# A change to a kernel

A Trainium2 kernel in raw Bass. Each change is traced through the code before it is run; then its result is given, and at the end why.

## The inputs

The reference program's inputs, by name, type and shape:

~~~text
L0_attn_hidden_states: float32 [8, 512, 128]
L0_attn_norm_w: float32 [128]
L0_attn_in_proj_w: float32 [128, 5152]
L0_attn_conv_w: float32 [3072, 4]
L0_attn_conv_b: float32 [3072]
L0_attn_dt_bias: float32 [32]
L0_attn_A_log: float32 [32]
L0_attn_D: float32 [32]
L0_attn_gate_norm_w: float32 [2048]
L0_attn_out_proj_w: float32 [2048, 128]
L0_ffn_ln1_g: float32 [128]
L0_ffn_ln1_b: float32 [128]
L0_ffn_w1: float32 [512, 128]
L0_ffn_b1: float32 [512]
L0_ffn_ln2_g: float32 [512]
L0_ffn_ln2_b: float32 [512]
L0_ffn_w2: float32 [128, 512]
L0_ffn_b2: float32 [128]
~~~

## The kernel

This version passes the check below. Parts that the changes do not touch are left out, as marked.

~~~python
from contextlib import ExitStack
import numpy as np
import concourse.bass as bass
from concourse import mybir
F32 = mybir.dt.float32
F32R = mybir.dt.float32r
BF16 = mybir.dt.bfloat16
ALU = mybir.AluOpType
ACT = mybir.ActivationFunctionType
AX_X = mybir.AxisListType.X
P = 128
NB, S, DM = 8, 512, 128
H, HP, G, NS, KW = 32, 64, 8, 64, 4
DI = H * HP
CH = S // P
NCH = NB * CH
UNITS, R = G // 2, 4
SLOTS = UNITS * R
TILES = 10
CONVS = 6
HID = 512
HT = HID // P
# ... lines 23 to 25 left out
DPROJ = DT0 + H
PLAN = [[2], [3, 4], [1, 0], [5]]
TAPS = [[(2, 1), (2, 2), (2, 3)], [(3, 1), (3, 2), (4, 1), (3, 3), (4, 2), (4, 3)],
        [(1, 1), (0, 1), (1, 2), (1, 3), (0, 2), (0, 3)], [(5, 1), (5, 2), (5, 3)]]
CONV_ORDER = [(q, t) for q in range(UNITS) for r in range(R) for t in PLAN[r]]
NCONV = len(CONV_ORDER)
def tap_numbers():
    found, n = {}, 0
    for q in range(UNITS):
        for r in range(R):
            for t, shift in TAPS[r]:
                found[q, t, shift] = n
                n += 1
    return found
TAP = tap_numbers()
NTAP = len(TAP)
# ... lines 42 to 50 stand in the diff
XO_SLOT = LAG_OUT
def back(b, n, lag):
    m = n - lag
    while m < 0:
        b, m = b - 1, m + SLOTS
    if isinstance(b, int) and not 0 <= b < NB:
        return None
    return b, m
def following(b):
    return None if isinstance(b, int) and b + 1 >= NB else b + 1
def misc_plan():
    plan = []
    for q in range(UNITS):
        for r in range(R):
            n = 4 * q + r
            if r == 0:
# ... lines 67 to 81 left out
MISC = misc_plan()
# ... lines 83 to 95 left out
def build(nc, hid_in, norm_w, in_w, conv_w, conv_b, dt_bias, a_log, d_skip, gnorm_w, out_w,
          ln1_g, ln1_b, w1, b1, ln2_g, ln2_b, w2, b2, out):
    ctx = ExitStack()
    with ctx:
# ... lines 100 to 103 left out
        def sem(name):
            return ctx.enter_context(nc.semaphore(name))
# ... lines 106 to 113 left out
        w_out = sb("w_out", [P, SLOTS, DM])
# ... lines 115 to 123 left out
        w2x = sb("w2x", [P, HT, WCOL])
        fg1 = sb("fg1", [P, 1])
        fb1 = sb("fb1", [P, 2])
        b1p = sb("b1p", [P, HT])
        b1s = sb("b1s", [P, HT])
        b2row = sb("b2row", [P, DM])
        bias2 = sb("bias2", [P, DM])
        qdiag = sb("qdiag", [P, DM])
# ... lines 132 to 134 left out
        xn_dram = nc.dram_tensor("xn_scratch", (P, NCH, DM), F32, kind="Internal").ap()
        res_dram = nc.dram_tensor("residual_scratch", (P, NCH, DM), F32, kind="Internal").ap()
        x1_dram = nc.dram_tensor("x1_scratch", (P, NCH, DM), F32, kind="Internal").ap()
        xn_hi = sb("xn_hi", [P, 2, S], F32R)
        xn_lo = sb("xn_lo", [P, 2, S], F32R)
        xn_stage = sb("xn_stage", [P, CH, DM])
        r_stage = sb("r_stage", [P, CH, DM])
# ... lines 142 to 163 left out
        bank = [pb(f"bank{i}", [P, S]) for i in range(8)]
        proj_bank, bc_bank, misc_bank, y_bank, out_bank = bank[0:2], bank[2:4], bank[4:6], bank[6], bank[7]
        def x_bank(b):
            return bank[6] if b == 0 else bank[b % 2]
        def tile_bank(b, n, t):
            if isinstance(b, int) and b == 0 and n < R:
                return bank[FIRST_BANKS[CONV_ORDER.index((0, t))]]
# ... lines 171 to 177 left out
        xg = [t.rearrange("p (c d) -> p c d", d=DM) for t in quarter]
# ... lines 179 to 182 left out
        mean, var = mv_in[:, :, 0], mv_in[:, :, 1]
        var_eps, root, newton, r1, r2, r12, res_scale, res_bias = (stat[:, 256 + 32 * i:288 + 32 * i] for i in range(8))
        ones_p = stat[:, 512:640]
        da3 = work[:, 4096:5632].bitcast(BF16).rearrange("p (k b i) -> p k b i", k=3, b=NB)
        pr3 = raw_w[:, 2048:3584].bitcast(BF16).rearrange("p (k b i) -> p k b i", k=3, b=NB)
        xn_cm = (sq, rbs)
        w_dt = raw_w2[:, DT0 - 4096:DT0 - 4096 + H]
        prod = raw_w[:, 1024:2048]
        zeros = bt[:, 0, :]
        da_cols, pr_cols = (t[:, :].rearrange("p (c b i) -> p c b i", c=CH, b=NB) for t in (da_parts, pr_parts))
        w_loaded = [sem(f"w_loaded_{q}") for q in range(UNITS)]
        aux_loaded = sem("aux_loaded")
        w2_loaded = sem("w2_loaded")
        wo_loaded = sem("wo_loaded")
        small_loaded = sem("small_loaded")
        x_loaded = [sem(f"x_loaded_{i}") for i in range(4)]
# ... lines 199 to 204 stand in the diff
        wdt_done = sem("wdt_done")
        xn0_t = sem("xn0_t")
        in_stats = sem("in_stats")
        in_aggr = sem("in_aggr")
        rstep_v = sem("rstep_v")
        rstep_a = sem("rstep_a")
        xn_done = sem("xn_done")
        xn_t = sem("xn_t")
        xn_copied = sem("xn_copied")
        resid = sem("resid")
        w_norm = sem("w_norm")
        whi = sem("whi")
        wlo = sem("wlo")
        raw_parts = sem("raw_parts")
        raw_parts_v = sem("raw_parts_v")
        da_part = sem("da_part")
# ... lines 221 to 260 left out
        hstep = sem("hstep")
# ... lines 262 to 271 left out
        rbc_copied = sem("rbc_copied")
        normed = sem("normed")
        x1_done = sem("x1_done")
# ... lines 275 to 292 left out
        f_add = sem("f_add")
        f_mm2 = sem("f_mm2")
# ... lines 295 to 297 left out
        f_out = sem("f_out")
        f_stored = sem("f_stored")
# ... lines 300 to 324 left out
        def raw_t(i):
            return work[:, 1024 * i:1024 * i + 1024].rearrange("p (c d) -> p c d", d=DM)
        qw, qt = conv[:, 0:2, :], conv[:, 2:4, :]
        ones = xn_stage[:, 0, :]
        qs = xn_stage[:, 1, :]
        q_magic = qs[:, 40:41]
        free_h = w_hi[:, 0:UNITS - 1, :, :].rearrange("p q t d -> p (q t d)")
        fhi = [free_h[:, S * k:S * k + S] for k in (0, 1)]
        flo = [free_h[:, S * k:S * k + S] for k in (2, 3)]
        dt_flat = dt_all[:, :, :].rearrange("p c h -> p (c h)")
        homes = [chan[:, 1, :], chan[:, 2, :], dt_flat[:, 0:S], dt_flat[:, S:2 * S], cbs[:, 0, :], cbs[:, 1, :], gate[:, 0, :]]
        fx = [t.rearrange("p (c d) -> p c d", d=DM) for t in homes] + [r_stage[:, :, :]]
        fxn = [t.rearrange("p (c d) -> p c d", d=DM) for t in (chan[:, 5, :], xdt[:, 0, :])]
        g2row, b2beta = chan[:, 3, :], chan[:, 4, :]
        fsq = [[xdt[:, 1, :], xdt[:, 2, :]], [chan[:, 3, :]] * 2, [chan[:, 4, :]] * 2, [cdec[:, 0, :]] * 2]
        fge = lm[:, :, :, :].rearrange("p (k a) b s -> p k (a b) s", k=2)
        fst = xn_stage[:, 2:4, :].rearrange("p c d -> p (c d)")
        bn_x = fst[:, 0:6 * CH].rearrange("p (c k) -> p c k", k=6)
# ... lines 343 to 352 stand in the diff
        def reach(eng, s, value):
            if value > 0:
                eng.wait_ge(s, value)
        def item(i):
            return 0 <= i < NB
        def tile_sources(q):
            found = []
            bsrc = raw_w2[:, P * q:P * q + P]
            csrc = raw_w2[:, G * NS + P * q:G * NS + P * q + P]
            found.append((0, (bsrc, lambda w: w[:, q, 0, :])))
            found.append((1, (csrc, lambda w: w[:, q, 1, :])))
            for t0, at in ((2, X0), (CONVS, Z0)):
                src = raw_w[:, at + 512 * q:at + 512 * q + 512].rearrange("p (a r d) -> p r a d", a=2, r=R)
                found.append((t0, (src, lambda w, t0=t0: w[:, q, t0:t0 + R, :].rearrange("p r (a d) -> p r a d", a=2))))
            return found
        NSMALL = 2 + 2 * UNITS * 2 + 4 + 4
        def conv_of(b, ci):
            return (sq, rbs)[ci - 4][:, :] if b == 0 and ci in (4, 5) else conv[:, ci % 4, :]
# ... lines 371 to 376 left out
        def _(sp):
# ... lines 378 to 385 left out
            with nc.allow_non_contiguous_dma(reason="small parameters"):
# ... lines 387 to 389 left out
                for a in range(2):
                    half = slice(HP * a, HP * a + HP)
                    for q in range(UNITS):
                        sp.dma_start(cw[half, q, 2:CONVS, :],
                                     conv_w[0:DI].rearrange("(q a r p) k -> q a p r k", q=UNITS, a=2, r=R)[q, a]).then_inc(small_loaded, 16)
                        sp.dma_start(cb_bias[half, q, 2:CONVS],
                                     conv_b[0:DI].rearrange("(q a r p) -> q a p r", q=UNITS, a=2, r=R)[q, a]).then_inc(small_loaded, 16)
                for t, at in ((0, DI), (1, DI + G * NS)):
                    sp.dma_start(cw[:, :, t, :], conv_w[at:at + G * NS].rearrange("(q p) k -> p q k", p=P)).then_inc(small_loaded, 16)
                    sp.dma_start(cb_bias[:, :, t], conv_b[at:at + G * NS].rearrange("(q p) -> p q", p=P)).then_inc(small_loaded, 16)
# ... lines 400 to 412 left out
            with nc.allow_non_contiguous_dma(reason="small parameters"):
                for a in range(2):
                    half = slice(HP * a, HP * a + HP)
                    for q in range(UNITS):
                        sp.dma_start(gnw[half, R * q:R * q + R],
                                     gnorm_w.rearrange("(q a r p) -> q a p r", q=UNITS, a=2, r=R)[q, a]).then_inc(aux_loaded, 16)
                        sp.dma_start(dskip[half, R * q:R * q + R],
# ... lines 420 to 441 left out
            def batch(b):
# ... lines 443 to 446 left out
                if not (isinstance(b, int) and b == 0):
                    sp.wait_ge(x1_done, b)
# ... lines 449 to 456 left out
            sp.dma_start(qw[:, 0, :].rearrange("p (t d) -> p t d", d=DM), w1.rearrange("(t p) d -> p t d", p=P)).then_inc(q_load, 16)
            sp.dma_start(qw[:, 1, :], w2).then_inc(q_load, 16)
            sp.dma_start(b2row[:, :], b2.rearrange("(o h) -> o h", o=1).broadcast_to([P, DM])).then_inc(b2_load, 16)
            def load(i):
                sp.dma_start(fx[i], x1_dram[:, CH * i:CH * i + CH, :]).then_inc(f_loaded[i], 16)
            sp.wait_ge(cdec_done, NB * SLOTS - R)
            sp.wait_ge(skipped, NB * SLOTS - 7)
            load(0)
            load(1)
            sp.wait_ge(skipped, NB * SLOTS - 6)
            sp.dma_start(g2row, ln2_g.rearrange("(o h) -> o h", o=1).broadcast_to([P, HID])).then_inc(rows_load, 16)
            sp.wait_ge(skipped, NB * SLOTS - 5)
            sp.dma_start(b2beta, ln2_b.rearrange("(o h) -> o h", o=1).broadcast_to([P, HID])).then_inc(rows_load, 16)
            sp.wait_ge(xdt_done, 2 * CH * NB * SLOTS)
            load(2)
            load(3)
            sp.wait_ge(m_done, NB * SLOTS)
            load(4)
# ... lines 475 to 484 stand in the diff
            gp.memset(neghalf[:, :], -0.5).then_inc(consts, 1)
            gp.memset(eps_c[:, :], EPS).then_inc(consts, 1)
            gp.memset(zeros, 0.0).then_inc(consts, 1)
            gp.memset(blockones[:, :], 0.0).then_inc(consts, 1)
            gp.wait_ge(consts, 5)
            i4 = ident4[:, :].rearrange("p (c i) -> p c i", c=CH)
            gp.affine_select(out=i4, in_=i4, compare_op=ALU.not_equal, fill=1.0, base=0,
                             pattern=[[0, CH], [-1, P]], channel_multiplier=1).then_inc(ident_done, 1)
            gp.wait_ge(ident_done, 1)
            for a in range(2):
                gp.memset(blockones[HP * a:HP * a + HP, a:a + 1], 1.0).then_inc(consts, 1)
                gp.wait_ge(consts, 6 + a)
            gp.memset(sel[:, :, :], 0.0).then_inc(consts, 1)
            gp.wait_ge(consts, 8)
            def select_rows(k, q):
                part = sel[32 * k:32 * k + 32, :, :].rearrange("k (q r) (a c) -> k q r a c", r=R, a=2)
# ... lines 501 to 517 left out
            def slot(b, n):
# ... lines 519 to 528 left out
                def normalise():
                    if back(b, n, LAG_NORM) is None:
                        return
                    bb, m = back(b, n, LAG_NORM)
                    if b == NB and m >= LATE_M:
                        return
                    v = m // R
                    after(gp, rbc_copied, UNITS, bb, v)
                    after(gp, sq_done, SLOTS, bb, m)
                    gp.tensor_tensor(gated[:, v % 2, m % R, :], gated[:, v % 2, m % R, :], rbs[:, :], ALU.mult).then_inc(normed, 1)
                def decay_product():
                    if back(b, n, LAG_M) is None:
                        return
                    bb, m = back(b, n, LAG_M)
                    mq, mr = divmod(m, R)
                    after(gp, cb_copied, 2 * UNITS, bb, 2 * mq + 1)
                    after(gp, xw_done, NXW * SLOTS, bb, NXW * (m + 1) - 1)
                    gp.tensor_tensor(lm[:, mr, :, :], lm[:, mr, :, :], cbs[:, :, :], ALU.mult).then_inc(m_done, 1)
                def square_sum():
                    if yy is None or yy[1] % R == 0:
                        return
                    bb, m = yy
                    after(gp, sq_done, SLOTS, bb, m)
                    after(gp, ssum_step, 3 * UNITS, bb, 3 * (m // R) + m % R - 2)
                    gp.tensor_tensor(ssum[:, m // R % 2, :], ssum[:, m // R % 2, :], sq[:, :], ALU.add).then_inc(ssum_step, 1)
                def root():
                    if back(b, n, LAG_VAR) is None:
                        return
                    bb, m = back(b, n, LAG_VAR)
                    v = m // R
                    after(gp, var_copied, UNITS, bb, v)
                    after(gp, rexp_done, UNITS, bb, v - 1)
# ... lines 561 to 568 stand in the diff
                    square_sum()
                    decay_product()
                else:
                    normalise()
                    decay_product()
                    square_sum()
            def row_root(i):
                if not item(i):
                    return
                gp.wait_ge(f_xaggr, CH * i + CH)
                gp.tensor_tensor(ve_x, mv_x[:, :, 1], eps_c[:, 0:CH], ALU.add).then_inc(f_xeps, 1)
                gp.wait_ge(f_xeps, i + 1)
                reach(gp, f_xn, CH * i)
                gp.tensor_tensor(r_x, ve_x, neghalf[:, 0:CH], ALU.pow).then_inc(f_xr, 1)
            def hidden_root(i):
                if not item(i):
                    return
                gp.wait_ge(f_y, 2 * i + 2)
                reach(gp, f_out, CH * i)
                gp.tensor_tensor(r_h, ve_h, neghalf[:, 0:CH], ALU.pow).then_inc(f_hr, 1)
            def add_bias(i):
# ... lines 590 to 593 left out
                gp.tensor_tensor(fx[i], fx[i], bias2[:, :].unsqueeze(1).broadcast_to([P, CH, DM]), ALU.add).then_inc(f_xb, 1)
            def add_squares(i):
                if not item(i):
                    return
                total = fsq[0][i % 2]
                gp.wait_ge(f_add_v, i + 1)
                for t in range(2, HT):
                    gp.wait_ge(f_sq, HT * i + t + 1)
                    reach(gp, f_add, (HT - 2) * i + t - 2)
                    gp.tensor_tensor(total, total, fsq[t][0], ALU.add).then_inc(f_add, 1)
# ... lines 604 to 624 left out
        def _(act):
# ... lines 626 to 630 left out
            def raw_copy(b):
# ... lines 632 to 634 left out
                act.activation(xn_cm[b % 2][:, :], bank[b % 2][:, :], ACT.Copy).then_inc(xn_copied, 1)
            def scale_weights(q):
                act.wait_ge(w_loaded[q], 16)
                for at in (X0, Z0):
                    src = raw_w[:, at + 512 * q:at + 512 * q + 512]
# ... lines 640 to 644 left out
            def start_tile(k):
# ... lines 646 to 650 left out
                act.activation(conv_of(0, k), bank[FIRST_BANKS[k]][:, :], ACT.Identity,
# ... lines 652 to 664 left out
            act.activation(xn_hi[:, 0, :], bank[6][:, :], ACT.Copy).then_inc(hi_done, 1)
# ... lines 666 to 691 left out
            for h in range(2):
                act.wait_ge(pr_t, 4 * h + 4)
                act.activation(da3[:, 0, 4 * h:4 * h + 4, 1:P], bank[2 + h][:, :].rearrange("p (b i) -> p b i", i=P)[:, :, 1:P],
# ... lines 695 to 710 left out
            def slot(b, n):
# ... lines 712 to 714 left out
                def weigh():
# ... lines 716 to 722 left out
                    for c in range(CH - 1):
                        for a in range(2):
                            half = slice(HP * a, HP * a + HP)
                            act.activation(xw[:, mr % 2, c, half], xdt[:, mr, P * c + HP * a:P * c + HP * a + HP], ACT.Copy,
# ... lines 727 to 736 left out
                def activate(k):
# ... lines 738 to 748 left out
                    elif t == 1:
# ... lines 750 to 753 left out
                def scale_x():
# ... lines 755 to 759 left out
                    for c in range(CH):
                        for a in range(2):
                            at = P * c + HP * a
                            head = 8 * (m // R) + 4 * a + r
                            dt_h = dt_all[:, bass.ds(bb * CH + c, 1), head:head + 1].rearrange("p c h -> p (c h)")
                            act.activation(xdt[:, r, at:at + HP], misc_of("xt", n)[:, at:at + HP], ACT.Copy, scale=dt_h).then_inc(xdt_done, 1)
# ... lines 766 to 817 left out
                def copy_factor():
# ... lines 819 to 827 left out
                    act.activation(rbs[:, :], misc_of("rbc", n), ACT.Copy).then_inc(rbc_copied, 1)
# ... lines 829 to 837 left out
                elif r == 1:
# ... lines 839 to 848 left out
                elif r == 2:
# ... lines 850 to 865 left out
            def gelu(i, t):
                act.wait_ge(f_mm1, HT * i + t + 1)
                if t == 0:
                    act.wait_ge(y_ready, NB * SLOTS - (2 if i == 0 else 0))
                    act.wait_ge(q_b1s, 1)
                    reach(act, f_mm2, i - 1)
                act.activation(fge[:, i % 2, t, :], h_bank[t % 2][:, :], ACT.Gelu, scale=qs[:, 12:13],
                               bias=b1s[:, t:t + 1]).then_inc(f_gelu, 1)
            def hidden_square(i, t):
                act.wait_ge(f_gelu, HT * i + t + 1)
                if t == 0:
                    act.wait_ge(skipped, NB * SLOTS - R)
                    act.wait_ge(q_rows, 2)
                    reach(act, f_mm2, i - 1)
                elif t == 1:
                    reach(act, f_add_v, i)
                else:
                    reach(act, f_add, (HT - 2) * (i - 1) + t - 1)
                act.activation(fsq[t][i % 2], fge[:, i % 2, t, :], ACT.Square).then_inc(f_sq, 1)
            def high_rows(i):
                if not item(i):
                    return
                act.wait_ge(f_t, i + 1)
                reach(act, f_mm1, HT * (i - 1))
                act.activation(fhi[i % 2], bank[0][:, :], ACT.Copy, scale=fg1[:, :]).then_inc(f_hi, 1)
            def step(i):
                gelu(i, 0)
                gelu(i, 1)
                high_rows(i + 1)
# ... lines 895 to 910 left out
            for k in range(SLOTS):
                act.activation(w_out[:, k, :], w_out[:, k, :], ACT.Copy, scale=gnw[:, k:k + 1]).then_inc(wo_scaled, 1)
            for n in range(R + 1, SLOTS):
                slot(0, n)
            for b in range(1, NB - 1):
                for n in range(SLOTS):
                    slot(b, n)
            for n in range(SLOTS):
                slot(NB - 1, n)
            for n in range(SLOTS):
                slot(NB, n)
                if n == 1:
                    act.wait_ge(q_load, 32)
                    for k in range(2):
                        act.activation(qt[:, k, :], qw[:, k, :], ACT.Abs, accum_out=qs[:, k:k + 1]).then_inc(q_abs, 1)
                if n == 4:
# ... lines 927 to 939 stand in the diff
                    act.wait_ge(q_t, 2)
                    act.activation(w2x[:, :, 0:DM], bank[3][:, :].rearrange("p (t d) -> p t d", d=DM), ACT.Copy).then_inc(q_copied, 1)
        @block.vector
        def _(dve):
            V = nc.vector
            V.memset(ones_p, 1.0).then_inc(ones_done, 1)
            V.memset(da3[:, :, :, 0:1].rearrange("p k b i -> p (k b) i"), 0.0)
            for i in range(4):
                dve.wait_ge(x_loaded[i], 16)
                for c in range(8):
                    V.bn_stats(bn_in[:, 8 * i + c, :], xg[i][:, c, :]).then_inc(in_stats, 1)
                dve.wait_ge(in_stats, 8 * i + 8)
                for c in range(8):
                    V.bn_aggr(mv_in[:, 8 * i + c, :], bn_in[:, 8 * i + c, :]).then_inc(in_aggr, 1)
            dve.wait_ge(in_aggr, NCH)
            step = 0
# ... lines 956 to 960 left out
            for k, r in enumerate((r1, r2)):
# ... lines 962 to 968 left out
                if k == 0:
                    dve.wait_ge(col_sum, 1)
                    V.scalar_tensor_tensor(out=w_dt, in0=bank[7][:, 0:H], scalar=-1.0 / DM, in1=w_dt,
# ... lines 972 to 979 left out
            def normalise_input(first, last):
                for k in range(first, last):
# ... lines 982 to 986 left out
            V.tensor_tensor(xn_lo[:, 0, :], bank[6][:, :], xn_hi[:, 0, :].bitcast(F32), ALU.subtract).then_inc(lo_done, 1)
# ... lines 988 to 1002 left out
            def slot(b, n):
# ... lines 1004 to 1022 left out
                def taps(first, last):
                    if real:
                        for t, shift in TAPS[r][first:last]:
                            conv_tap(t, shift)
                def state_step(c):
# ... lines 1028 to 1031 left out
                    if c == 0:
                        after(dve, s_ready, SLOTS, bb, m)
                        after(dve, y_ready, SLOTS, bb, m - 2)
                        V.tensor_copy(hpk[:, m % 2, 0, :], sbank[:, 0:NS]).then_inc(hstep, 1)
                    else:
                        after(dve, hstep, 3 * SLOTS, bb, 3 * m + c - 1)
                        V.scalar_tensor_tensor(out=hpk[:, m % 2, c, :], in0=hpk[:, m % 2, c - 1, :],
                                               scalar=pend[:, m % R, c:c + 1], in1=sbank[:, NS * c:NS * c + NS],
                                               op0=ALU.mult, op1=ALU.add).then_inc(hstep, 1)
# ... lines 1041 to 1059 left out
                def output_rows():
# ... lines 1061 to 1066 left out
                    V.tensor_tensor(xs, out_bank[:, :].rearrange("p (c d) -> p c d", d=DM), xs, ALU.add).then_inc(x1_done, 1)
# ... lines 1068 to 1082 left out
                elif r == 1:
# ... lines 1084 to 1092 left out
                elif r == 2:
# ... lines 1094 to 1112 left out
                if b == NB and n >= LATE_M + LAG_NORM - SLOTS and back(b, n, LAG_NORM) is not None:
                    bb, m = back(b, n, LAG_NORM)
                    v = m // R
                    after(dve, rbc_copied, UNITS, bb, v)
# ... lines 1117 to 1124 left out
            for k in range(2):
                dve.wait_ge(dt_mm, 4 * k + 4)
                V.tensor_tensor(raw3[:, 16 * k:16 * k + 16, :], bank[2 + k][:, :].rearrange("p (c h) -> p c h", h=H),
# ... lines 1128 to 1150 left out
            for h in range(2):
                dve.wait_ge(da_part, h + 1)
                V.tensor_tensor(rest[0][:, 4 * h:4 * h + 4, :], bank[2 + h][:, :].rearrange("p (b i) -> p b i", i=P),
                                da3[:, 0, 4 * h:4 * h + 4, :], ALU.subtract).then_inc(da_rest, 1)
                for b in range(4 * h, 4 * h + 4):
                    V.tensor_tensor_scan(prod[:, P * b:P * b + P], bank[2 + h][:, P * (b % 4):P * (b % 4) + P], zeros[:, :], 1.0,
# ... lines 1157 to 1167 left out
            def row_stats(i):
# ... lines 1169 to 1172 left out
                else:
                    dve.wait_ge(x1_done, NB)
                reach(dve, f_xn, CH * i)
                for c in range(CH + 1):
                    if c > 0:
                        dve.wait_ge(f_xstats, CH * i + c)
                    if c < CH:
                        V.bn_stats(bn_x[:, c, :], fx[i][:, c, :]).then_inc(f_xstats, 1)
                    if c > 0:
                        V.bn_aggr(mv_x[:, c - 1, :], bn_x[:, c - 1, :]).then_inc(f_xaggr, 1)
            def row_normalise(i):
                if not item(i):
                    return
                dve.wait_ge(f_xr, i + 1)
                reach(dve, f_t, i - 1)
                if i == 0:
                    dve.wait_ge(skipped, NB * SLOTS - R)
                if i == 1:
                    dve.wait_ge(y_ready, NB * SLOTS - 3)
                for c in range(CH):
                    V.tensor_scalar(fxn[i % 2][:, c, :], fx[i][:, c, :], mv_x[:, c, 0:1], r_x[:, c:c + 1],
                                    ALU.subtract, ALU.mult).then_inc(f_xn, 1)
            def low_rows(i):
                if not item(i):
                    return
                dve.wait_ge(f_hi, i + 1)
                reach(dve, f_mm1, HT * (i - 1))
                V.scalar_tensor_tensor(out=flo[i % 2], in0=bank[0][:, :], scalar=fg1[:, :], in1=fhi[i % 2].bitcast(F32),
                                       op0=ALU.mult, op1=ALU.subtract).then_inc(f_lo, 1)
# ... lines 1202 to 1208 stand in the diff
                V.tensor_tensor(ms_h, ms_h, ms_h, ALU.mult).then_inc(f_ms, 1)
                dve.wait_ge(f_ms, 3 * i + 3)
                for h in range(2):
                    reach(dve, f_hr, i)
                    V.scalar_tensor_tensor(out=ve_h[:, 2 * h:2 * h + 2].unsqueeze(2), in0=squares(i, h), scalar=HID * EPS,
                                           in1=ms_h[:, 2 * h:2 * h + 2].unsqueeze(2), op0=ALU.add, op1=ALU.subtract).then_inc(f_y, 1)
            def results(i):
                if not item(i):
                    return
                dve.wait_ge(f_hr, i + 1)
# ... lines 1219 to 1224 stand in the diff
                if not item(i):
                    return
                dve.wait_ge(f_sq, HT * i + 2)
                V.tensor_tensor(fsq[0][i % 2], fsq[0][i % 2], fsq[1][0], ALU.add).then_inc(f_add_v, 1)
            def step(i):
                hidden_variance(i - 2)
                row_stats(i + 2)
                results(i - 2)
                low_rows(i + 1)
                row_normalise(i + 2)
                first_squares(i)
            for n in range(R, SLOTS):
                if n == R + 2:
                    dve.wait_ge(pr_moved, MOVES)
                slot(0, n)
            for b in range(1, NB - 1):
                for n in range(SLOTS):
                    slot(b, n)
            qn = 0
            q_mean, q_scale, q_inv, q_neg, q_gain, q_sum = (qs[:, 4 + 4 * k:6 + 4 * k] for k in (0, 1, 2, 4, 5, 6))
# ... lines 1245 to 1254 left out
            def quantise_first():
                dve.wait_ge(q_tot, 1)
                qchain(V.tensor_scalar(q_mean, bank[0][:, 0:2], 1.0 / (HID * DM), EPS, ALU.mult, ALU.max))
# ... lines 1258 to 1268 left out
            def hidden_bias():
                dve.wait_ge(q_b1, 1)
                V.scalar_tensor_tensor(out=b1s[:, :].unsqueeze(2), in0=bank[3][:, 0:2 * HT].rearrange("p (t k) -> p t k", k=2)[:, :, 0:1],
                                       scalar=q_inv[:, 0:1], in1=b1p[:, :].unsqueeze(2), op0=ALU.mult, op1=ALU.add).then_inc(q_b1s, 1)
            def centre_second():
                dve.wait_ge(q_acc, 2)
                V.memset(w2x[:, :, DM:WCOL], float(HID) ** -0.5)
                qchain(V.tensor_scalar(q_neg, qs[:, 16:18], -1.0 / HID, None, ALU.mult))
                qchain(V.tensor_scalar(q_gain, q_inv, float(HID) ** 0.5, None, ALU.mult))
                V.tensor_scalar(qw[:, 1, :], qw[:, 1, :], q_neg[:, 0:1], q_gain[:, 1:2], ALU.add, ALU.mult).then_inc(q_w2, 1)
                qchain(V.tensor_tensor(q_sum, qs[:, 16:18], q_inv, ALU.mult))
                V.tensor_scalar(qdiag[:, :], ident, q_sum[:, 1:2], None, ALU.mult).then_inc(q_diag, 1)
            for n in range(SLOTS):
                slot(NB - 1, n)
            for n in range(SLOTS):
                slot(NB, n)
                if n == 0:
                    V.memset(ones, 1.0).then_inc(q_ones, 1)
                    V.memset(q_magic, -MAGIC).then_inc(q_ones, 1)
                if n == 1:
                    row_stats(0)
                if n == 3:
                    quantise_first()
                if n == 4:
                    row_normalise(0)
                    row_stats(1)
# ... lines 1295 to 1304 stand in the diff
                    dve.wait_ge(b2_load, 16)
                    V.tensor_tensor(bias2[:, :], bank[4][:, 0:DM], b2row[:, :], ALU.add).then_inc(q_bias2, 1)
                for i in DVE_STEPS.get(n, ()):
                    step(i)
        @block.tensor
        def _(pe):
            MM, TR = nc.tensor.matmul, nc.tensor.transpose
            pe.wait_ge(ident_done, 1)
            def transpose_xn(src, dst):
                for c in range(CH):
                    last = TR(dst[:, P * c:P * c + P], src[:, c, :], ident)
                last.then_inc(xnt_ready, 1)
            def dt_products(b):
                pe.wait_ge(xn_copied, b + 1)
                pe.wait_ge(wdt_done, 1)
                for c in range(CH):
                    at = H * (CH * (b % 4) + c)
                    last = MM(bank[2 + b // 4][:, at:at + H], xn_cm[b % 2][:, P * c:P * c + P], w_dt, start=True, stop=True)
                last.then_inc(dt_mm, 1)
            def misc_free(b, n, kind, k=0):
                at = misc_position(kind, n, k)
                bb = b
                while True:
                    at -= 2
                    if at < 0:
                        at, bb = at + len(MISC), bb - 1
                        if isinstance(bb, int) and bb < 0:
                            return
                    pn, pkind, lag, pk = MISC[at]
# ... lines 1334 to 1342 left out
                elif pkind == "bt":
                    after(pe, bt_copied, UNITS, wb, wm // R)
                elif pkind == "xt":
                    xdt_there(pe, wb, wm)
                elif pkind == "s":
                    after(pe, hstep, 3 * SLOTS, wb, 3 * wm + 2)
                elif pkind == "var":
                    after(pe, var_copied, UNITS, wb, wm // R)
                elif pkind == "rbc":
                    after(pe, rbc_copied, UNITS, wb, wm // R)
# ... lines 1353 to 1368 left out
            def project(b, n, t, who):
# ... lines 1370 to 1381 left out
                MM(out_b, wh, hi, start=True, stop=False)
                MM(out_b, wh, lo, start=False, stop=False)
                MM(out_b, wl, hi, start=False, stop=True).then_inc(z_ready if t == "z" else proj_ready, 1)
            def spread(bb, m, k):
# ... lines 1386 to 1398 left out
                MM(bc_bank[i % 2][:, :].rearrange("p (c i) -> p c i", c=CH), sel[:, m, first:first + P],
                   (pr_cols if k == 2 else da_cols)[:, :, bb, :], start=True, stop=True).then_inc(bc_ready, 1)
            def slot(b, n):
# ... lines 1402 to 1408 left out
                def transposes():
# ... lines 1410 to 1415 left out
                    for c in range(CH):
                        last = TR(misc_of("xt", n)[:, P * c:P * c + P], chan[:, chan_of(mq, 2 + mr), P * c:P * c + P], ident)
                    last.then_inc(xt_ready, 1)
# ... lines 1419 to 1422 left out
                def states():
# ... lines 1424 to 1430 left out
                    for c in range(CH - 1):
                        for a in range(2):
                            half = slice(HP * a, HP * a + HP)
                            last = MM(misc_of("s", n)[half, NS * c:NS * c + NS], bt[:, c, half], xw[:, m % 2, c, half],
                                      start=True, stop=True)
                    last.then_inc(s_ready, 1)
                def out_product():
# ... lines 1438 to 1444 left out
                    if m == 0:
                        after(pe, x1_done, 1, bb, -1)
                        pe.wait_ge(wo_scaled, SLOTS)
                    for c in range(CH):
                        tok = slice(P * c, P * c + P)
                        last = MM(out_bank[:, tok], gated[:, (m // R) % 2, m % R, tok], w_out[:, m, :],
                                  start=(m == 0 and c == 0), stop=(m == SLOTS - 1 and c == CH - 1))
                    last.then_inc(out_step, 1)
# ... lines 1453 to 1455 left out
                def y_within():
# ... lines 1457 to 1462 left out
                    for c in range(CH):
                        tok = slice(P * c, P * c + P)
                        for a in range(2):
                            half = slice(HP * a, HP * a + HP)
                            MM(y_bank[half, tok], xdt[:, mr, P * c + HP * a:P * c + HP * a + HP], lm[:, mr, a, tok],
                               start=(c == 0), stop=False)
                def y_states():
# ... lines 1470 to 1473 left out
                    after(pe, hstep, 3 * SLOTS, bb, 3 * m + 2)
                    after(pe, cdec_done, SLOTS, bb, m)
                    for c in range(1, CH):
                        tok = slice(P * c, P * c + P)
                        for a in range(2):
                            half = slice(HP * a, HP * a + HP)
                            last = MM(y_bank[half, tok], hpk[half, m % 2, c - 1, :], cdec[half, mr, tok], start=False, stop=(c == CH - 1))
                    last.then_inc(y_ready, 1)
                def variance():
# ... lines 1483 to 1488 left out
                    for c in range(CH):
                        last = MM(misc_of("var", n)[:, 2 * c:2 * c + 2], ssum[:, v % 2, P * c:P * c + P], blockones[:, :], start=True, stop=True)
                    last.then_inc(var_ready, 1)
                def b_transposes():
# ... lines 1493 to 1495 left out
                    for c in range(CH):
                        last = TR(misc_of("bt", n)[:, P * c:P * c + P], chan[:, 0, P * c:P * c + P], ident)
                    last.then_inc(bt_ready, 1)
# ... lines 1499 to 1501 left out
                def cb_products():
# ... lines 1503 to 1509 left out
                    for c in range(CH):
                        tok = slice(P * c, P * c + P)
                        for a in range(2):
                            half = slice(HP * a, HP * a + HP)
                            last = MM(misc_of("cb", n, a)[:, tok], chan[half, 0, tok], chan[half, chan_of(v, 1), tok],
                                      start=True, stop=True)
                            if c == CH - 1:
                                last.then_inc(cb_ready, 1)
                def factor_transposes():
# ... lines 1519 to 1524 left out
                    for c in range(CH):
                        last = TR(misc_of("rbc", n)[:, P * c:P * c + P], rexp[:, 2 * c:2 * c + 2, :].rearrange("p a d -> p (a d)"), ident)
                    last.then_inc(rbc_ready, 1)
# ... lines 1528 to 1545 left out
                elif r == 1:
# ... lines 1547 to 1557 left out
                elif r == 2:
# ... lines 1559 to 1579 left out
            def first_product(i, t):
# ... lines 1581 to 1583 left out
                reach(pe, f_gelu, HT * i + t - 1)
# ... lines 1585 to 1588 left out
                MM(h_bank[t % 2][:, :], w, fhi[i % 2], start=True, stop=False)
                MM(h_bank[t % 2][:, :], w, flo[i % 2], start=False, stop=True).then_inc(f_mm1, 1)
            def row_transposes(i):
                if not item(i):
                    return
                pe.wait_ge(f_xn, CH * i + CH)
                reach(pe, f_lo, i)
                if i == 0:
                    pe.wait_ge(q_step, 1)
                for c in range(CH):
                    last = TR(bank[0][:, P * c:P * c + P], fxn[i % 2][:, c, :], ident)
                last.then_inc(f_t, 1)
            def second_product(i, c):
                if not item(i):
                    return
                half = c // 2
                if c == 0:
# ... lines 1606 to 1612 stand in the diff
                        pe.wait_ge(skipped, NB * SLOTS)
                    elif k == 2:
                        pe.wait_ge(q_bias2, 1)
                at = WCOL * (c % 2)
# ... lines 1617 to 1623 stand in the diff
                    return
# ... lines 1625 to 1631 stand in the diff
                row_transposes(i + 1)
                second_product(i - 1, 0)
                first_product(i, 2)
                second_product(i - 1, 1)
                first_product(i, 3)
# ... lines 1637 to 1642 stand in the diff
                    pe.wait_ge(xn_copied, b - 1)
                for c in range(CH):
                    last = TR(bank[b % 2][:, P * c:P * c + P], xg[b // 2][:, CH * (b % 2) + c, :], ident)
                last.then_inc(xn_t, 1)
            raw_transposes(0)
            raw_transposes(1)
            pe.wait_ge(w_norm, 1)
            pe.wait_ge(ones_done, 1)
            MM(bank[7][:, 0:H], ones_p, w_dt, start=True, stop=True).then_inc(col_sum, 1)
            for b in range(2, NB):
                raw_transposes(b)
                dt_products(b - 2)
                if b == 6:
                    pe.wait_ge(xn_done, CH)
                    for c in range(CH):
                        last = TR(bank[6][:, P * c:P * c + P], raw_t(0)[:, c, :], ident)
                    last.then_inc(xn0_t, 1)
# ... lines 1660 to 1667 left out
            for b in range(NB):
                last = TR(bank[2 + b // 4][:, P * (b % 4):P * (b % 4) + P], wk[4][:, P * b:P * b + P], ident).then_inc(pr_t, 1)
# ... lines 1670 to 1679 left out
            for n in range(SLOTS):
                slot(NB, n)
                if n == 2:
# ... lines 1683 to 1685 left out
                    MM(bank[0][:, 0:2], ones, qs[:, 0:2], start=True, stop=True).then_inc(q_tot, 1)
                if n == 4:
                    pe.wait_ge(q_one, 1)
                    pe.wait_ge(cdec_done, NB * SLOTS)
                    for t in range(HT):
                        last = TR(bank[2][:, P * t:P * t + P], qt[:, 0, P * t:P * t + P], ident)
                    last.then_inc(q_t, 1)
                if n == 5:
                    pe.wait_ge(q_copied, 1)
                    for t in range(HT):
                        last = MM(bank[3][:, 2 * t:2 * t + 2], w1q[:, P * t:P * t + P].bitcast(F32), fb1[:, :], start=True, stop=True)
                    last.then_inc(q_b1, 1)
                if n == 6:
                    row_transposes(0)
                for i in PE_STEPS.get(n, ()):
                    step(i)
                if n == 6:
                    pe.wait_ge(q_w2, 1)
                    pe.wait_ge(q_b1s, 1)
                    for t in range(HT):
                        last = TR(bank[3][:, P * t:P * t + P], qw[:, 1, P * t:P * t + P], ident)
                    last.then_inc(q_t, 1)
# ... lines 1708 to 1713 stand in the diff
        "L0_ffn_b2"]
def kernel(**inputs):
    import concourse.bacc as _bacc
    from concourse.bass_utils import run_bass_kernel_spmd as _run
    nc = _bacc.Bacc("TRN2", target_bir_lowering=False, num_devices=1)
    arrays, args = {}, []
    for name in _INS:
        a = np.ascontiguousarray(inputs[name])
        arrays[f"in_{name}"] = a
        args.append(nc.dram_tensor(f"in_{name}", a.shape, mybir.dt.from_np(a.dtype), kind="ExternalInput").ap())
    out = nc.dram_tensor("out_tokens", (NB, S, DM), F32, kind="ExternalOutput").ap()
    build(nc, *args, out)
    r = _run(nc, [arrays], core_ids=[0])
    return r.results[0]["out_tokens"]
~~~

## The check

Each version is built for the chip and then run in the instruction-level simulator with its race detector on. The run must end, and the outputs must be finite and agree with the reference within bounds. A version can fail by a data race, a semaphore race, a deadlock, NaN or inf, wrong values, a read of memory that it has not written, or a refusal by the build. The simulator fills memory that was never written with NaN and refuses most reads of bytes that still belong to an earlier tile.

## Change 1, to the kernel above

~~~diff
--- before.py
+++ after.py
@@ -42,9 +42,10 @@
 LAG_SSD, LAG_M, LAG_STATE, LAG_Y, LAG_SUM, LAG_VAR, LAG_FACTOR, LAG_NORM, LAG_OUT = 4, 5, 6, 7, 8, 12, 13, 14, 15
 NXW = 2 * (CH - 1)
 LATE_M = SLOTS - 8
-PE_STEPS = {6: (0,), 8: (1,), 10: (2,), 14: (3,), 15: (4, 5, 6, 7, 8)}
+PE_STEPS = {6: (0,), 8: (1,), 10: (2,), 14: (3,), 15: (4, 5, 6, 7)}
 ACT_STEPS = {7: (0,), 8: (1,), 13: (2,), 14: (3,), 15: (4, 5, 6, 7)}
 DVE_STEPS = {7: (0,), 8: (1,), 13: (2,), 14: (3,), 15: (4, 5, 6, 7, 8, 9)}
+RESULT_BANKS = [3, 6, 4] * 3 + [7, 5, 3, 6, 4, 7, 5]
 POOL_STEPS = {7: (0,), 8: (1,), 13: (2,), 14: (3,), 15: (4, 5, 6, 7, 8, 9)}
 WCOL = DM + 2
 XN_SLOT = 7
@@ -199,6 +200,8 @@
         consts = sem("consts")
         ident_done = sem("ident_done")
         sel_done = sem("sel_done")
+        f_tail = sem("f_tail")
+        gelu_there = sem("gelu_there")
         ones_done = sem("ones_done")
         warm = sem("warm")
         col_sum = sem("col_sum")
@@ -343,10 +346,12 @@
         mv_x = fst[:, 32:32 + 2 * CH].rearrange("p (c k) -> p c k", k=2)
         ve_x, r_x = fst[:, 48:48 + CH], fst[:, 64:64 + CH]
         ms_h, ve_h, r_h = fst[:, 128:128 + CH], fst[:, 144:144 + CH], fst[:, 160:160 + CH]
-        h_bank, res_bank = (bank[1], bank[2]), (bank[3], bank[6], bank[4])
+        h_bank = (bank[1], bank[2])
         def result_bank(i, half):
-            return res_bank[(2 * i + half) % 3]
+            return bank[RESULT_BANKS[2 * i + half]]
         def sums(i, half):
+            if i == NB - 1:
+                return result_bank(i, half)[:, 2 * WCOL + 4:2 * WCOL + 8].rearrange("p (c k) -> p c k", k=2)[:, :, 0:1]
             return result_bank(i, half)[:, 0:2 * WCOL].rearrange("p (c k) -> p c k", k=WCOL)[:, :, DM:DM + 1]
         def squares(i, half):
             return result_bank(i, half)[:, 2 * WCOL:2 * WCOL + 4].rearrange("p (c k) -> p c k", k=2)[:, :, 0:1]
@@ -475,10 +480,14 @@
             load(5)
             sp.wait_ge(gated_done, NB * SLOTS - 3)
             load(6)
-            for i in range(NB):
+            for i in range(NB - 1):
                 sp.wait_ge(f_out, CH * i + CH)
                 sp.dma_start(out[i].rearrange("(c p) d -> p c d", p=P), fx[i]).then_inc(f_stored, 16)
-            sp.wait_ge(f_stored, 16 * NB)
+            for h in range(2):
+                sp.wait_ge(f_out, CH * (NB - 1) + 2 * h + 2)
+                sp.dma_start(out[NB - 1].rearrange("(c p) d -> p c d", p=P)[:, 2 * h:2 * h + 2, :],
+                             fx[NB - 1][:, 2 * h:2 * h + 2, :]).then_inc(f_stored, 16)
+            sp.wait_ge(f_stored, 16 * (NB + 1))
         @block.gpsimd
         def _(gp):
             gp.memset(ident4[:, :], 0.0).then_inc(consts, 1)
@@ -561,8 +570,12 @@
                     gp.tensor_tensor(rtok[:, :], vtok[:, :], neghalf[:, 0:2 * CH], ALU.pow).then_inc(rstd_done, 1)
                 gate_product()
                 if r == 0:
-                    decay_product()
-                    normalise()
+                    if b == NB:
+                        normalise()
+                        decay_product()
+                    else:
+                        decay_product()
+                        normalise()
                     root()
                 elif r == 3:
                     normalise()
@@ -927,13 +940,14 @@
                     act.wait_ge(q_t, 1)
                     act.wait_ge(q_ones, 2)
                     act.activation(w1q[:, :], bank[2][:, :], ACT.Identity, bias=q_magic).then_inc(q_copied, 1)
+                if n == 5:
+                    act.activation(qs[:, 42:43], q_magic, ACT.Gelu).then_inc(gelu_there, 1)
                 if n == 6:
+                    high_rows(0)
                     for k in range(2):
                         act.wait_ge(q_rows, k + 1)
                         act.activation(qw[:, 0, :], (qw[:, 1, :], qt[:, 1, :])[k], ACT.Copy, accum_out=qs[:, 16 + k:17 + k]).then_inc(q_acc, 1)
                         act.wait_ge(q_acc, k + 1)
-                if n == 7:
-                    high_rows(0)
                 for i in ACT_STEPS.get(n, ()):
                     step(i)
                 if n == 7:
@@ -1202,7 +1216,10 @@
             def hidden_variance(i):
                 if not item(i):
                     return
-                dve.wait_ge(f_mm2, i + 1)
+                if i < NB - 1:
+                    dve.wait_ge(f_mm2, i + 1)
+                else:
+                    dve.wait_ge(f_tail, 1)
                 for h in range(2):
                     V.tensor_copy(ms_h[:, 2 * h:2 * h + 2].unsqueeze(2), sums(i, h)).then_inc(f_ms, 1)
                 dve.wait_ge(f_ms, 3 * i + 2)
@@ -1219,6 +1236,8 @@
                 dve.wait_ge(f_xb, i + 1)
                 for c in range(CH):
                     at = WCOL * (c % 2)
+                    if i == NB - 1 and c >= 2:
+                        dve.wait_ge(f_tail, c)
                     V.scalar_tensor_tensor(out=fx[i][:, c, :], in0=result_bank(i, c // 2)[:, at:at + DM], scalar=r_h[:, c:c + 1],
                                            in1=fx[i][:, c, :], op0=ALU.mult, op1=ALU.add).then_inc(f_out, 1)
             def first_squares(i):
@@ -1295,10 +1314,10 @@
                 if n == 5:
                     quantise_second()
                 if n == 6:
+                    low_rows(0)
+                    hidden_bias()
                     row_normalise(1)
-                    hidden_bias()
                 if n == 7:
-                    low_rows(0)
                     centre_second()
                 if n == 8:
                     dve.wait_ge(q_const, 1)
@@ -1606,7 +1625,14 @@
                     pe.wait_ge(f_gelu, HT * i + HT)
                 if c % 2 == 0:
                     k = 2 * i + half
-                    reach(pe, f_out, 2 * (k - 3) + 2)
+                    users = [j for j in range(k) if RESULT_BANKS[j] == RESULT_BANKS[k]]
+                    if users:
+                        pe.wait_ge(f_out, 2 * users[-1] + 2)
+                    elif RESULT_BANKS[k] == 7:
+                        pe.wait_ge(x1_done, NB)
+                    elif RESULT_BANKS[k] == 5:
+                        pe.wait_ge(rbc_copied, NB * UNITS)
+                        pe.wait_ge(hstep, 3 * NB * SLOTS)
                     if k == 0:
                         pe.wait_ge(q_copied, 2)
                     elif k == 1:
@@ -1617,7 +1643,10 @@
                 for t in range(HT):
                     last = MM(result_bank(i, half)[:, at:at + WCOL], fge[:, i % 2, t, P * c:P * c + P], w2x[:, t, :],
                               start=(t == 0), stop=(t == HT - 1))
-                if c == CH - 1:
+                if i == NB - 1:
+                    if c >= 2:
+                        last.then_inc(f_tail, 1)
+                elif c == CH - 1:
                     last.then_inc(f_mm2, 1)
             def square_sums(i):
                 if not item(i):
@@ -1625,7 +1654,8 @@
                 pe.wait_ge(f_add, (HT - 2) * (i + 1))
                 for c in range(CH):
                     at = 2 * WCOL + 2 * (c % 2)
-                    MM(result_bank(i, c // 2)[:, at:at + 2], fsq[0][i % 2][:, P * c:P * c + P], ones[:, 0:2], start=True, stop=True)
+                    last = MM(result_bank(i, c // 2)[:, at:at + 2], fsq[0][i % 2][:, P * c:P * c + P], ones[:, 0:2], start=True, stop=True)
+                return last
             def step(i):
                 first_product(i, 0)
                 first_product(i, 1)
@@ -1637,6 +1667,18 @@
                 second_product(i - 1, 2)
                 square_sums(i - 1)
                 second_product(i - 1, 3)
+            def last_item():
+                i = NB - 1
+                second_product(i, 0)
+                second_product(i, 1)
+                for c in range(CH):
+                    at = 2 * WCOL + 4 + 2 * (c % 2)
+                    for t in range(HT):
+                        MM(result_bank(i, c // 2)[:, at:at + 2], fge[:, i % 2, t, P * c:P * c + P], w2x[:, t, DM:WCOL],
+                           start=(t == 0), stop=(t == HT - 1))
+                square_sums(i).then_inc(f_tail, 1)
+                second_product(i, 2)
+                second_product(i, 3)
             def raw_transposes(b):
                 pe.wait_ge(x_loaded[b // 2], 16)
                 if b >= 2:
@@ -1708,6 +1750,7 @@
                     pe.wait_ge(q_diag, 1)
                     pe.wait_ge(hstep, 3 * NB * SLOTS)
                     MM(bank[4][:, 0:DM], ones, qdiag[:, :], start=True, stop=True).then_inc(q_const, 1)
+            last_item()
 _INS = ["L0_attn_hidden_states", "L0_attn_norm_w", "L0_attn_in_proj_w", "L0_attn_conv_w", "L0_attn_conv_b",
         "L0_attn_dt_bias", "L0_attn_A_log", "L0_attn_D", "L0_attn_gate_norm_w", "L0_attn_out_proj_w",
         "L0_ffn_ln1_g", "L0_ffn_ln1_b", "L0_ffn_w1", "L0_ffn_b1", "L0_ffn_ln2_g", "L0_ffn_ln2_b", "L0_ffn_w2",
~~~

### Trace

**Step 1, the diff in order.**
- Tables: `PE_STEPS[15]` loses step 8; `RESULT_BANKS` is added.
- Semaphores `f_tail` and `gelu_there` are added.
- `result_bank` uses the table. `sums(7, h)` moves to columns 2*WCOL+4..2*WCOL+8.
- SP: item 7 is stored in two halves; the final wait is 16*(NB+1).
- Pool: for `b == NB`, r == 0, `normalise` precedes `decay_product`.
- ACT: a Gelu into `qs[:, 42:43]` at n=5; `high_rows(0)` moves from n=7 to n=6.
- DVE `hidden_variance(7)` waits `f_tail` 1; `results(7)` waits `f_tail` c for c=2,3.
- DVE: `low_rows(0)` moves to n=6, ahead of `hidden_bias` and `row_normalise(1)`.
- PE: new bank-free waits in `second_product`; item 7 increments `f_tail`; `square_sums` returns its last matmul; `last_item()` runs after the loop.

**Step 2, the bank table.** Its length is 9+7 = 16, for k = 0..15: 3,6,4,3,6,4,3,6,4,7,5,3,6,4,7,5. For k=3 the user is 0, so the wait is `f_out` 2, as before. k=9 (bank 7, first use) waits `x1_done` NB; `output_rows` increments `x1_done` on its read of `out_bank`. k=10 (bank 5) waits `rbc_copied` 32 and `hstep` 384. The other misc kinds (xt, bt, cb, var) feed those results or were waited for by PE in earlier slots. k=11 waits `f_out` 14, k=14 waits 20, k=15 waits 22. Each names the last reader of the bank's preceding half, so reuse is covered.

**Step 3, can k=15 starve?** `f_out` 22 needs `results(5)` c=0,1, which is DVE `step(7)`. That needs `f_mm2` 6, from `second_product(5, 3)` in PE `step(6)`. PE has issued it before `last_item`. No cycle.

**Step 4, the dropped f_mm2 increment.** It now reaches 7. Its printed waits are `reach(act, f_mm2, i - 1)`, at most 6, and `hidden_variance(i < 7)`, at most 7. All can be met. PE step 8 would only have served `second_product(7, ...)` and `square_sums(7)`; `last_item` replaces them.

**Step 5, f_tail counting.** `square_sums(7).then_inc(f_tail, 1)` gives 1, `second_product(7, 2)` gives 2, c=3 gives 3. All come from PE in order, since matmuls complete in program order. `results` c=2 waits 2 and c=3 waits 3. Semaphore counts are unambiguous.

**Step 6, columns and written bits for item 7.** WCOL=130. Products use 0..260, squares 260..264, sums 264..268, within 512 fp32. The sum groups run t=0..3 with start only at t=0 and nothing interleaved; each group finishes before another start clears the bits. A later start clears bits but not data. The sums equal columns DM of the former product. Values hold.

**Step 7, bank 7 for item 7.** `second_product(7, 0)` and `(7, 1)`, sums c=0,1 and squares c=0,1 all land before `f_tail` 1. PE writes bank 7 no more. DVE's `sums(7, 0)`, `squares(7, 0)` and the result reads c=0,1 are ordered by that wait.

**Step 8, bank 5 for item 7.** What does PE do after `f_tail` becomes 1? It issues `second_product(i, 2)` and `second_product(i, 3)`: eight matmuls into `result_bank(7, 1)` = bank[5], columns 0..260, all partitions. DVE, released by `dve.wait_ge(f_tail, 1)`, runs `V.tensor_copy(ms_h[:, 2 * h:2 * h + 2]..., sums(i, h))`; for h=1 it reads bank[5], columns 264..268. It then reads `squares(7, 1)`, columns 260..264 of bank[5], as `in0` of `scalar_tensor_tensor`.

Does anything hold PE's c=2 until these reads finish? In `second_product`, c=2 gives k=15, whose wait is `f_out` 22, an item 5 count. It says nothing about `hidden_variance(7)`. No line closes it. Byte columns are disjoint, but the PSUM rule in the Trainium skill is by bank and quadrant: TensorE writing while VectorE reads the same bank and quadrant is a collision even at disjoint columns.

**Step 9, a second instance.** `results(7)` c=2 waits `f_tail` 2 and reads bank[5] columns 0..128. PE goes straight from c=2 to c=3, four more matmuls into bank[5] columns 130..260. Nothing orders the read against them. The former code incremented `f_mm2` only at c == CH-1, after all writes to both banks, so it had neither overlap.

**Step 10, does timing make it real?** `f_tail` 1 is followed at once by eight 130-column matmuls. DVE needs a semaphore hop and one four-partial-element copy from bank 7 before it reads bank 5. If DVE is idle at its wait, the reads fall within or near that stream. If DVE is late the accesses may miss each other, yet they stay unordered.

**Step 11, ACT's Gelu.** `q_magic` was waited for by `q_ones` 2 at n=4. Column 42 lies outside the printed `qs` uses (0..2, 4..30, 40). SBUF scalar output is legal, and nothing reads the column. `gelu_there` has no waiter, which is harmless.

**Step 12, early high and low rows.** ACT at n=6 waits `f_t` 1, incremented by `row_transposes(0)` on PE at n=6, which needs `f_xn` 4 (DVE n=4) and `q_step`. DVE `low_rows(0)` waits `f_hi` 1 from ACT n=6. `hidden_bias` needs `q_b1` from PE n=5. PE `step(0)` needs these rows and later `f_xn` 8 from `row_normalise(1)`, which does not depend on `step(0)`. No cycle appears; the slot bodies are partly left out. The `w_hi` bytes were read by PE ahead of `f_t`.

**Step 13, Pool order.** At b=NB, n=0 and 4, `normalise` takes m=2 and 6; `rbc_copied` for v=0,1 stems from factor transposes at lag 13, in earlier slots. It cannot depend on the postponed `decay_product` of m=10 or 14.

**Step 14, SP stores.** `f_out` 30 covers chunks 0,1 and 32 covers 2,3. Nine stores make 144 = 16*9. The first DMA reads chunks 0,1 while DVE writes 2,3: disjoint SBUF bytes.

**Step 15, weighing.** Arithmetic, counts and progress hold. The remaining fault is bank 5 in the tail: DVE reads of sums, squares and chunk 2 are unordered with PE writes to that bank, on every schedule. The expected first failure is a PSUM bank conflict at `hidden_variance(7)`. The doubt is whether disjoint columns are compared by bank or by byte; by bytes alone the version would pass.

Verdict before the run: it fails with a data race (chance of passing: 35 in 100).

### Result

The version failed with a data race.

~~~text
PsumBankConflict: PSUM bank conflict (core 0): PE WRITE(bank5) and the earlier DVE READ(bank5) both use PSUM bank 5, partitions 0-31, and nothing orders them: the earlier instruction is DVE instruction #1956 and engine PE is only synchronized with DVE instructions through #1949.
Prior Instruction I-11402 : DVE TensorScalarPtr out=[dt.float32@cbs_set+640:[[1024, 128], [1, 128]]] in=[dt.float32@bank5_set+130:[[512, 128], [1, 128]], dt.float32@xn_stage_set+417:[[512, 128], [1, 1]], dt.float32@cbs_set+640:[[1024, 128], [1, 128]]] op0=AluOpType.mult reverse0=False op1=AluOpType.add reverse1=False apply_transpose=False is_tensor_scalar_addr=False is_scalar_tensor_tensor=True is_tensor_tensor_scan=False negate_second_output=False  update:S[f_out]++1
Current Instruction I-19812 :  PE Matmult out=[dt.float32@bank5_set+264:[[512, 128], [1, 2]]] in=[dt.float32@w2x_set+128:[[520, 128], [1, 2]], dt.float32@lm_set+2304:[[4096, 128], [1, 128]]] start_tensor_calc=True stop_tensor_calc=False tile_size=(128, 128) tile_position=(0, 0) 
~~~

## Trying a fix

PE wants to write bank 5 at column 264 while the DVE read of bank 5 at column 130 is unordered. Column 264 is the first `last_item` sums matmul of c=2, item 7; `cbs_set+640` is `fx[5]` chunk 1, so the read is `results(5)`, c=1, the increment of `f_out` to 22. PE knows DVE only through #1949, by count `first_squares(6)`, reached over `f_add` 14; the read is #1956. The wait for `f_out` 22 stands inside `second_product(i, 2)`, but the added sums loop and `square_sums(i)` write `result_bank(7, 1)` before it. Step 2 missed this. Steps 8 and 9 name two further bank 5 overlaps. The repair tried here keeps early sums out of bank 5 and reads its products after the last write. Moving all of them to bank 7 serves both the first fault and step 8; an earlier wait would leave step 8.

~~~diff
--- before.py
+++ after.py
@@ -352,7 +352,11 @@
         def sums(i, half):
             if i == NB - 1:
-                return result_bank(i, half)[:, 2 * WCOL + 4:2 * WCOL + 8].rearrange("p (c k) -> p c k", k=2)[:, :, 0:1]
+                at = 2 * WCOL + 8 + 4 * half
+                return result_bank(i, 0)[:, at:at + 4].rearrange("p (c k) -> p c k", k=2)[:, :, 0:1]
             return result_bank(i, half)[:, 0:2 * WCOL].rearrange("p (c k) -> p c k", k=WCOL)[:, :, DM:DM + 1]
         def squares(i, half):
+            if i == NB - 1:
+                at = 2 * WCOL + 4 * half
+                return result_bank(i, 0)[:, at:at + 4].rearrange("p (c k) -> p c k", k=2)[:, :, 0:1]
             return result_bank(i, half)[:, 2 * WCOL:2 * WCOL + 4].rearrange("p (c k) -> p c k", k=2)[:, :, 0:1]
         def reach(eng, s, value):
@@ -1237,6 +1241,6 @@
                 for c in range(CH):
                     at = WCOL * (c % 2)
-                    if i == NB - 1 and c >= 2:
-                        dve.wait_ge(f_tail, c)
+                    if i == NB - 1 and c == 2:
+                        dve.wait_ge(f_tail, 3)
                     V.scalar_tensor_tensor(out=fx[i][:, c, :], in0=result_bank(i, c // 2)[:, at:at + DM], scalar=r_h[:, c:c + 1],
                                            in1=fx[i][:, c, :], op0=ALU.mult, op1=ALU.add).then_inc(f_out, 1)
@@ -1654,6 +1658,7 @@
                 pe.wait_ge(f_add, (HT - 2) * (i + 1))
                 for c in range(CH):
-                    at = 2 * WCOL + 2 * (c % 2)
-                    last = MM(result_bank(i, c // 2)[:, at:at + 2], fsq[0][i % 2][:, P * c:P * c + P], ones[:, 0:2], start=True, stop=True)
+                    k, half = (c, 0) if i == NB - 1 else (c % 2, c // 2)
+                    at = 2 * WCOL + 2 * k
+                    last = MM(result_bank(i, half)[:, at:at + 2], fsq[0][i % 2][:, P * c:P * c + P], ones[:, 0:2], start=True, stop=True)
                 return last
             def step(i):
@@ -1673,7 +1678,7 @@
                 second_product(i, 1)
                 for c in range(CH):
-                    at = 2 * WCOL + 4 + 2 * (c % 2)
+                    at = 2 * WCOL + 8 + 2 * c
                     for t in range(HT):
-                        MM(result_bank(i, c // 2)[:, at:at + 2], fge[:, i % 2, t, P * c:P * c + P], w2x[:, t, DM:WCOL],
+                        MM(result_bank(i, 0)[:, at:at + 2], fge[:, i % 2, t, P * c:P * c + P], w2x[:, t, DM:WCOL],
                            start=(t == 0), stop=(t == HT - 1))
                 square_sums(i).then_inc(f_tail, 1)
~~~

Item 7 now keeps squares in columns 260 to 268 and sums in 268 to 276 of bank 7, which PE leaves alone after `f_tail` 1. Bank 5 is first written behind `f_out` 22 and first read at `f_tail` 3, a count PE reaches without DVE work on item 7. Starts clear bits only of finished groups. Wrong columns or a hidden fault in the final store or a left-out line remain possible, but look less likely than a pass. Chance of passing: 88 in 100.

The patched version passed the check.

The pass confirms that the three moves together order every bank access the check saw; no run tested one alone, and none was made on a chip. The patch cures the fault: item 7's first write to bank 5 follows its reuse wait, and its reads follow the last write. It gives up only the overlap of chunk 2's result with the c=3 product; the early start of the variance and of chunks 0 and 1 stays. The words "without DVE work on item 7" in the try are too wide: before `f_tail` 1 PE waits in `square_sums(7)` for `f_add` 16, which rests on DVE's `first_squares(7)`. That work is in DVE `step(7)`, ahead of `hidden_variance(7)` and `results(7)` in `step(9)`, so the waits for `f_tail` close no cycle.

## Why change 1 failed

The rule on the Trainium skill's PSUM page is per bank and partition quadrant, not per column. A reuse wait inside a routine protects only the writes issued after it.

The kernel before the change called `square_sums` only after `second_product(i - 1, 2)`, hence after its wait, and had no separate sum matmuls. It raised `f_mm2` once, after the last write to both banks of an item.

On a chip, a TensorE write overlapping a VectorE read in one bank and quadrant raises `PSUM_COLLISION` even at disjoint columns, and can corrupt the read; whether these two would overlap in time is not run.

The trace in hindsight. The trace reached the right verdict by other pairs than the reported one. Steps 8 and 9 decided it, with item 7's own reads against later writes in bank 5; those pairs are real by the code, not named by the message, and absent from the patched version.

Step 2, "so reuse is covered", is false: the sums at c=2,3 are written ahead of the wait. The squares are written ahead of it too, but `f_add` 16 in `square_sums(7)` rests on `first_squares(7)`, which DVE runs after `results(5)`, so they are ordered after the item 5 reads. Step 10, "four-partial-element copy", is false: the copy takes two elements per partition. Step 13, "of m=10 or 14", is false: `LAG_M` is 5, so at n=0 and 4 the postponed `decay_product` takes m=11 and 15; the order it argues for still holds. Step 15, "at `hidden_variance(7)`", is false: the reported read belongs to item 5.

The result settles step 15's doubt: disjoint columns of one bank are flagged. Step 2 on the other misc kinds and step 12 on the `w_hi` reads rested on left-out lines.

To carry over. When matmuls are added or moved ahead of a routine that holds a PSUM bank's reuse wait, find the first write to that bank in issue order and check that this wait, or another that orders the write after the bank's last read, precedes it. After each early signal, check which bank and quadrants PE writes next against what the released engine reads.
